# A change to a kernel

A Trainium2 kernel in raw Bass. Each change is traced through the code before it is run; then its result is given, and at the end why.

## The inputs

The reference program's inputs, by name, type and shape:

~~~text
x: float32 [16, 128, 256]
ctx_2048: float32 [16, 128, 256]
g_xattn: float32 [2]
g_ffn: float32 [2]
L0_xattn_Wq: float32 [256, 256]
L0_xattn_bq: float32 [256]
L0_xattn_Wkv: float32 [256, 512]
L0_xattn_bkv: float32 [512]
L0_xattn_Wp: float32 [256, 256]
L0_xattn_bp: float32 [256]
L0_ffn_w_norm: float32 [256]
L0_ffn_w_router: float32 [256, 32]
L0_ffn_w_gate: float32 [32, 256, 176]
L0_ffn_w_up: float32 [32, 256, 176]
L0_ffn_w_down: float32 [32, 176, 256]
L0_ffn_sw_gate: float32 [256, 704]
L0_ffn_sw_up: float32 [256, 704]
L0_ffn_sw_down: float32 [704, 256]
L0_ffn_w_shared_gate: float32 [256, 1]
L1_xattn_time_decay: float32 [256]
L1_xattn_time_first: float32 [256]
L1_ffn_gate_w: float32 [256, 8]
L1_ffn_w_gate: float32 [8, 256, 176]
L1_ffn_w_up: float32 [8, 256, 176]
L1_ffn_w_down: float32 [8, 176, 256]
L1_ffn_sw_gate: float32 [256, 352]
L1_ffn_sw_up: float32 [256, 352]
L1_ffn_sw_down: float32 [352, 256]
~~~

## The kernel

This version passes the check below. Parts that the changes do not touch are left out, as marked.

~~~python
from contextlib import ExitStack, contextmanager
import numpy as np
import concourse.bass as bass
from concourse import mybir
ALU = mybir.AluOpType
ACT = mybir.ActivationFunctionType
AX = mybir.AxisListType
F32 = mybir.dt.float32
BF16 = mybir.dt.bfloat16
F16 = mybir.dt.float16
U8 = mybir.dt.uint8
U16 = mybir.dt.uint16
U32 = mybir.dt.uint32
ds = bass.ds
P = 128
ROUND = 12582912.0
LN_EPS = 1e-5
RMS_EPS = 1e-6
FAR = float(1 << 20)
class Mark:
    def __init__(self, name, rel, loop):
        self.name, self.rel, self.loop = name, rel, loop
class Loop:
    def __init__(self, number, i, n, per, start):
        self.number, self.i, self.n, self.per, self.start, self.open = number, i, n, per, start, True
class Ledger:
    HEAD_START = 1024
    def __init__(self, nc, ctx):
        self.nc = nc
        self.engines = {"pe": nc.tensor, "dve": nc.vector, "act": nc.scalar, "pool": nc.gpsimd, "sp": nc.sync}
        self.sem = {n: ctx.enter_context(nc.semaphore(f"finished_{n}")) for n in ("pe", "dve", "act", "pool")}
        self.count = {n: self.HEAD_START for n in self.sem}
        self.loop = None
        self.loops = 0
        self.seen = {}
        for n in self.sem:
            self.engines[n].sem_inc(self.sem[n], self.HEAD_START)
    def done(self, name, instruction):
        self.count[name] += 1
        instruction.then_inc(self.sem[name], 1)
        return Mark(name, self.count[name], self.loop)
# ... lines 42 to 68 left out
    def run(self, name, after, build):
        self.wait(name, after)
        return self.done(name, build(self.engines[name]))
# ... lines 72 to 84 left out
    def meet(self):
        marks = [Mark(n, self.count[n], None) for n in self.sem]
        for waiter in self.engines:
            self.wait(waiter, marks)
def program(nc, a, out, stop=None):
    x, ctx_in = a["x"], a["ctx_2048"]
    B, T, C = x.shape
    NT = B
    NTOK = NT * T
    H = 16
    HD = C // H
    CK = C // P
    NPAIR = H // 2
    KB = 64
    E0, K0, F0 = a["L0_ffn_w_gate"].shape[0], 4, a["L0_ffn_w_gate"].shape[2]
    CAP = 128
# ... lines 101 to 103 left out
    FC = F0 // 2
    G = 4
    NG = NT // G
    assert T == P and F0 == F1 and CK == 2 and NTOK == 2048
    W_AT, D_AT, ID_AT = C, C + 4, C + 8
    RW = C + 9
    NSUM = NTOK + 512
    dispatched = nc.dram_tensor("dispatched_rows", [E0 * CAP, RW], F32).ap()
    sums = [nc.dram_tensor(f"expert_sums_{k}", [NSUM, C], F32).ap() for k in range(2)]
    NBLOCKS1 = -(-(NTOK * K1 // P + E1) // 8) * 8
    dispatched1 = nc.dram_tensor("dispatched_rows_1", [NBLOCKS1 * P, RW], F32).ap()
    sums1 = [nc.dram_tensor(f"expert_sums_1_{k}", [NSUM, C], F32).ap() for k in range(2)]
    ZEROED = (E0 * CAP + NBLOCKS1 * P + 4 * NSUM) // 512
    with ExitStack() as whole:
        led = Ledger(nc, whole)
        def sem(name):
            return whole.enter_context(nc.semaphore(name))
        def dve(after, build):
            return led.run("dve", after, build)
        def act(after, build):
            return led.run("act", after, build)
        def pool(after, build):
            return led.run("pool", after, build)
        def buffers(stack):
            return lambda name, shape, dt=F32: stack.enter_context(nc.sbuf_tensor(name, shape, dt))
        sb = buffers(whole)
        bank = whole.enter_context(nc.psum_tensor("bank", [P, 8, 512], F32))
        def flat(b0, b1):
            return bank[:, b0:b1, :].rearrange("p b n -> p (b n)")
        def matmuls(after, groups):
            led.wait("pe", after)
            for dst, terms in groups:
                for n, (lhsT, rhs) in enumerate(terms):
                    mm = nc.tensor.matmul(dst, lhsT, rhs, start=(n == 0), stop=(n == len(terms) - 1))
            return led.done("pe", mm)
        def transposes(after, pairs, ident):
            led.wait("pe", after)
            for dst, src in pairs:
                mm = nc.tensor.transpose(dst, src, ident)
            return led.done("pe", mm)
        def previous_iteration(waiter, *names):
            for n in names:
                led.wait(waiter, [Mark(n, led.loop.per[n], led.loop)], back=1)
# ... lines 147 to 165 left out
        before, every = sb("before", [P, P], BF16), sb("every", [P, P], BF16)
# ... lines 167 to 175 left out
        with ExitStack() as attention:
# ... lines 177 to 183 left out
            with ExitStack() as prepare:
# ... lines 185 to 199 left out
                def fetch_tokens(g):
                    nc.sync.dma_start(x_sb[:, g * G:(g + 1) * G, :], xr[:, g * G:(g + 1) * G, :]).then_inc(s_x[g], 16)
                    nc.scalar.dma_start(ctx_sb[:, g * G:(g + 1) * G, :], cr[:, g * G:(g + 1) * G, :]).then_inc(s_ctx[g], 16)
# ... lines 203 to 243 left out
                def tile_stats(t, ready):
                    return dve(ready, lambda e: e.bn_stats(stats[:, t, :], x_sb[:, t, :]))
                def layer_stats(m, t0=0, t1=NT):
                    led.wait("dve", [m])
                    for t in range(t0, t1):
                        m = dve([], lambda e: e.bn_aggr(mv[:, t, :], stats[:, t, :]))
                    m = act([m, m_eps], lambda e: e.activation(std[:, t0:t1], mv[:, t0:t1, 1], ACT.Sqrt, bias=eps_ln[:], scale=1.0))
                    m = dve([m], lambda e: e.reciprocal(rstd[:, t0:t1], std[:, t0:t1]))
                    return dve([m], lambda e: e.scalar_tensor_tensor(nmr[:, t0:t1], mv[:, t0:t1, 0], -1.0, rstd[:, t0:t1], ALU.mult, ALU.mult))
                def first_stats(t0, t1):
                    for t in range(t0, t1):
                        if t % G == 0:
                            nc.vector.wait_ge(s_x[t // G], 16)
                        m = tile_stats(t, [])
                    return layer_stats(m, t0, t1)
# ... lines 259 to 264 left out
                M = {}
                def turned_in(src, banks, after):
                    return transposes(after, [(flat(*banks)[:, (c * G + k) * P:(c * G + k + 1) * P], src[:, k, c * P:(c + 1) * P])
                                              for c in range(CK) for k in range(G)], ident[:])
                def project(m_in, srcT, w, c0, bias, banks):
                    return matmuls(m_in, [(flat(*banks)[:, k * C:(k + 1) * C],
                                           [(ones_row[:], bias[:])] + [(srcT[:, c, k * P:(k + 1) * P], w[:, c, c0:c0 + C]) for c in range(CK)])
                                          for k in range(G)])
# ... lines 273 to 283 left out
                def q_products(g):
                    M["q product", g] = project([M["x turned", g], M.get(("q read", g - 1))], xnT, wq, 0, bq_row, (2, 4))
                def k_products(g):
                    cT = ctxT[:, :, g * G * P:(g + 1) * G * P]
                    M["k product", g] = project([M["c turned", g], M.get(("k read", g - 1))], cT, wkv, 0, bk_row, (4, 6))
                def v_products(g):
                    cT = ctxT[:, :, g * G * P:(g + 1) * G * P]
                    m = matmuls([], [(bank[:, c, :], [(wkv[:, k, C + c * P:C + (c + 1) * P], cT[:, k, :]) for k in range(CK)]) for c in range(CK)])
                    for c in range(CK):
                        M["v out", g] = act([m], lambda e: e.activation(vT[:, c, g * G * P:(g + 1) * G * P], bank[:, c, :], ACT.Identity,
                                                                        bias=bv[:, c:c + 1], scale=1.0))
                def value_maxima(g):
                    M["v max", g] = dve([M["v out", g]], lambda e: e.tensor_reduce(vmax[:, :, g], vT[:, :, g * G * P:(g + 1) * G * P], AX.X, ALU.max,
                                                                                   apply_absolute_value=True))
                def quantise(m_in, banks, premult, sc, rc, y):
                    src = flat(*banks).rearrange("p (t h d) -> p (t h) d", t=G, h=H)
                    m = dve([m_in], lambda e: e.tensor_reduce(rc, src, AX.X, ALU.max, apply_absolute_value=True))
                    m_s = dve([m], lambda e: e.tensor_scalar(sc, rc, premult / 127.0, 1e-8, ALU.mult, ALU.max))
                    m = dve([m_s], lambda e: e.reciprocal(rc, sc))
                    if premult != 1.0:
                        m = dve([m], lambda e: e.tensor_scalar(rc, rc, premult, None, ALU.mult))
                    m_y = dve([m], lambda e: e.tensor_tensor(y, src, rc.unsqueeze(2).broadcast_to([P, G * H, HD]), ALU.mult))
                    m = dve([m_y], lambda e: e.tensor_scalar(y, y, 127.0, -127.0, ALU.min, ALU.max))
                    return m_s, m_y, m
                def heads(buffer):
                    return buffer[:].rearrange("p t (h d) -> p (t h) d", h=H)
                def thirds(buffer, r):
                    return buffer[:, :, :, r * HD:(r + 1) * HD].rearrange("p t h d -> p (t h) d")
                def quantise_q(g):
                    sc = sq_all[:, g * G * H:(g + 1) * G * H]
                    m_s, M["q read", g], m = quantise(M["q product", g], (2, 4), 0.25, sc, small[:, 0, :], heads(y1))
                    pool([m_s], lambda e: e.tensor_scalar(nsq_all[:, g * G * H:(g + 1) * G * H], sc, -1.0, None, ALU.mult))
                    m = dve([m, M.get(("q thrice", g - 1))], lambda e: e.tensor_scalar(qint[:], y1[:], ROUND, -ROUND, ALU.add, ALU.add))
                    led.wait("act", [m, M.get(("q back", g - 1, 3))])
                    for r in range(3):
                        M["q thrice", g] = act([], lambda e: e.copy(thirds(qrep, r), heads(qint)))
                def quantise_k(g):
                    sc = small[:, 1, :]
                    _, M["k read", g], m = quantise(M["k product", g], (4, 6), 1.0, sc, small[:, 2, :], heads(y2))
                    m = dve([m], lambda e: e.tensor_scalar(y2[:], y2[:], ROUND, -ROUND, ALU.add, ALU.add))
                    m = dve([m], lambda e: e.tensor_tensor(heads(y2), heads(y2), sc.unsqueeze(2).broadcast_to([P, G * H, HD]), ALU.mult))
                    m = act([m, M.get(("k turn", g - 1, 3))], lambda e: e.copy(thirds(ksplit, 0), heads(y2)))
                    m = dve([m], lambda e: e.tensor_tensor(heads(y2), heads(y2), thirds(ksplit, 0), ALU.subtract))
                    m = act([m], lambda e: e.copy(thirds(ksplit, 1), heads(y2)))
                    M["k split", g] = dve([m], lambda e: e.tensor_tensor(thirds(ksplit, 2), heads(y2), thirds(ksplit, 1), ALU.subtract))
                def turn_back(what, g, m_in, src, put):
                    for k in range(G):
                        view = bank[:, 6 + k % 2, :].bitcast(BF16)
                        m = transposes([m_in, M.get("bank free %d" % (k % 2))],
                                       [(view[:, p * P:(p + 1) * P], src[:, k, 2 * p:2 * p + 2, :].rearrange("p h d -> p (h d)"))
                                        for p in range(NPAIR)], ident_b[:])
                        M[what + " turn", g, k] = m
                        M[what + " back", g, k] = M["bank free %d" % (k % 2)] = put(g, k, m, view.rearrange("p (a n) -> p a n", a=NPAIR))
                def put_q(g, k, m, view):
                    return act([m], lambda e: e.copy(qT_all[:, :, (g * G + k) * P:(g * G + k + 1) * P], view))
                def put_k(g, k, m, view):
                    first = g * G * P + (k // 2) * 2 * P + k % 2
                    return dve([m], lambda e: e.tensor_copy(kT[:, :, first:first + 2 * P - 1:2], view))
# ... lines 342 to 386 left out
            NBLOCK = NTOK // 512
            NHEAD = NT * H
            NBLK = NHEAD * NBLOCK
            NUNIT = 2 * NHEAD
# ... lines 391 to 394 left out
            LEAD, BEHIND = 6 * NBLOCK, 5
# ... lines 396 to 404 left out
            def half(n):
                return slice(KB * (n % 2), KB * (n % 2) + KB)
            def last_reduction(block):
                return 2 * (block // 3) + (1 if block % 3 == 2 else 0)
            NRED = last_reduction(NBLK - 1) + 1
# ... lines 410 to 458 left out
            EARLY, AHEAD = 5, 10
            NPIECE = 3 * EARLY + 1
# ... lines 461 to 463 left out
            def turned_bank(h):
                return bank[:, 0 if h == 0 else (2 * h - 1) % 3, :]
            def product_bank(h):
                return bank[:, (2 * h + 2) % 3, :]
            def turn_attention(pe, h):
                pe.wait_ge(s_max, NRED)
                pe.wait_ge(s_ofree, 2 * (h + 1))
                if h == 2:
                    pe.wait_ge(s_aT, 1)
                if h >= 3:
                    pe.wait_ge(s_res, h - 2)
                for c in range(CK):
                    for k in range(2):
                        mm = pe.transpose(turned_bank(h)[:, (2 * c + k) * P:(2 * c + k + 1) * P], attn[:, 2 * h + k, c * P:(c + 1) * P], ident[:])
                mm.then_inc(s_att, 1)
            def project_tile(pe, h, k):
                if k == 0:
                    pe.wait_ge(s_aT, h + 1)
                for c in range(CK):
                    mm = pe.matmul(product_bank(h)[:, k * C:(k + 1) * C], aT[:, h % 2, c, k * P:(k + 1) * P], wp[:, c, :],
                                   start=(c == 0), stop=(c == CK - 1))
                if k == 1:
                    mm.then_inc(s_prod, 1)
            def take_turned(ve, h):
                ve.wait_ge(s_att, h + 1)
                ve.tensor_copy(aT[:, h % 2, :, :].rearrange("p c n -> p (c n)"), turned_bank(h)).then_inc(s_aT, 1)
            def add_projected(ve, h):
                two = x_sb[:, 2 * h:2 * h + 2, :].rearrange("p t c -> p (t c)")
                ve.wait_ge(s_prod, h + 1)
                ve.scalar_tensor_tensor(two, product_bank(h), tgates[:, 0:1], two, ALU.mult, ALU.add).then_inc(s_res, 1)
            def token_stats(ve, g):
                ve.wait_ge(s_res, 2 * g + 2)
                for t in range(g * G, (g + 1) * G):
                    i = ve.bn_stats(stats[:, t, :], x_sb[:, t, :])
                i.then_inc(s_bn, 1)
                ve.wait_ge(s_bn, g + 1)
                for t in range(g * G, (g + 1) * G):
                    i = ve.bn_aggr(mv[:, t, :], stats[:, t, :])
                i.then_inc(s_st, 1)
            def early_projection(pe, piece, u):
                if u < NUNIT - AHEAD or piece == NPIECE:
                    return piece
                h, part = divmod(piece + 2, 3)
                if piece == 0:
                    turn_attention(pe, 0)
                elif part == 0:
                    turn_attention(pe, h)
                else:
                    project_tile(pe, h - 1, part - 1)
                return piece + 1
# ... lines 514 to 530 left out
            def finish_tile(ve, t):
                ve.wait_ge(s_rn, t + 1)
                ve.reciprocal(rnorm[:, t % 2, :], rnorm[:, t % 2, :]).then_inc(s_rnv, 1)
                ve.wait_ge(s_rnv, t + 1)
                ve.wait_ge(s_val, H * (t + 1))
                ve.tensor_tensor(attn[:, t, :].rearrange("p (h d) -> p h d", h=H),
                                 bank[:, 7, 0:C].rearrange("p (h d) -> p h d", h=H),
                                 rnorm[:, t % 2, :].unsqueeze(2).broadcast_to([P, H, HD]), ALU.mult).then_inc(s_ofree, 1)
# ... lines 539 to 571 left out
            def pad_queries(sp, t):
                for parity in range(2):
                    rows = slice(KB * parity, KB * parity + KB)
                    sp.dma_start(query2[rows, t % 2, parity:H:2, :], qT_all[rows, :, t * P:(t + 1) * P]).then_inc(s_q2[t % 2], 16)
# ... lines 576 to 589 left out
            def make_biases(po, i):
                n0, k = group_of[i]
                sh = shift[:, n0:n0 + k]
                po.wait_ge(s_shift, i + 1)
                po.tensor_tensor(sh, sh, nsq_all[:, n0:n0 + k], ALU.mult).then_inc(s_scaled, 1)
                po.wait_ge(s_scaled, i + 1)
                po.tensor_scalar(bias[:, n0:n0 + k], sh, LN255, None, ALU.add).then_inc(s_bias, 1)
# ... lines 597 to 637 left out
        def load(s, dst, src):
            nc.sync.dma_start(dst, src).then_inc(s, 16)
        def silu_times_up(after, rhs, gate_w, up_w, widths, hT, sil, free):
            mh = None
            for c, w in enumerate(widths):
                b = free["n"] % 2
                free["n"] += 1
                mg = matmuls(after + [free["gate", b]], [(bank[0:w, b, :], [(gate_w(c, k), rhs(k)) for k in range(CK)])])
                mu = matmuls([free["up", b]], [(bank[0:w, 2 + b, :], [(up_w(c, k), rhs(k)) for k in range(CK)])])
                ms = act([mg, free["up", b]], lambda e: e.activation(sil[0:w, b, :], bank[0:w, b, :], ACT.Silu))
                mh = dve([ms, mu, free["hidden"]], lambda e: e.tensor_tensor(hT[0:w, c, :], sil[0:w, b, :], bank[0:w, 2 + b, :], ALU.mult))
                free["gate", b], free["up", b] = ms, mh
            return mh
        def nothing_read():
            return {("gate", 0): None, ("gate", 1): None, ("up", 0): None, ("up", 1): None, "hidden": None, "n": 0}
        def top_experts(sr, logits, E, K, tag, ready):
            pr = sr(tag + "pr", [P, NT, E])
# ... lines 655 to 738 left out
        def dispatch(s_done, dest, K, rows, target, m_d):
            led.wait("pool", m_d)
            for t in range(NT):
                for k in range(K):
                    nc.gpsimd.indirect_dma_start(out=target, out_offset=bass.IndirectOffsetOnAxis(ap=dest[:, t, k:k + 1], axis=0),
                                                 in_=rows[:, t, :], in_offset=None, bounds_check=target.shape[0] - 1,
                                                 oob_is_err=False).then_inc(s_done, 16)
# ... lines 746 to 760 left out
        def expert_buffers(stack, tag):
            s_ = buffers(stack)
            return (s_(tag + "erow", [P, 8, RW]), s_(tag + "erowT", [P, 2, CK * P]), s_(tag + "esil", [P, 2, F0]), s_(tag + "eh", [P, 2, F0]),
                    s_(tag + "ehT", [FC, 2, 2 * P]), s_(tag + "yrow", [P, 4, C]))
        def expert_stage(tag, stack, nblocks, K, source, sums, weights, own_buffers, load_weights=None, before_rows=None, before_tensor=None, beside=None):
# ... lines 766 to 777 left out
            def added_by(block):
                return s_add[block % 2], 16 * (block // 2 + 1)
# ... lines 780 to 793 left out
            def expert_tensor(pe):
                def turn_rows(b):
                    pe.wait_ge(s_row[b % SLOTS], 16 * (b // SLOTS + 1))
                    if b >= 1:
                        pe.wait_ge(s_rowsT, b)
                    for c in range(CK):
                        mm = pe.transpose(bank[:, 0, c * P:(c + 1) * P], erow[:, b % SLOTS, c * P:(c + 1) * P], ident[:])
                    mm.then_inc(s_turned, 1)
                def hidden(b):
                    gate_up, _ = weights(b)
                    pe.wait_ge(s_rowsT, b + 1)
                    if b >= 2:
                        pe.wait_ge(s_h, b - 1)
                    for c in range(CK):
                        mm = pe.matmul(bank[:, 1 + b % 2, 0:F2], erowT[:, b % 2, c * P:(c + 1) * P], gate_up(c), start=(c == 0), stop=(c == CK - 1))
                    mm.then_inc(s_hid, 1)
                def turn_hidden(b):
                    pe.wait_ge(s_h, b + 1)
                    if b >= 1:
                        pe.wait_ge(s_hT, b)
                    for c in range(2):
                        mm = pe.transpose(bank[0:FC, 3, c * P:(c + 1) * P], eh[:, b % 2, c * FC:(c + 1) * FC], ident[:])
                    mm.then_inc(s_hturn, 1)
                def answer(b):
                    _, down = weights(b)
                    pe.wait_ge(s_hT, b + 1)
                    if b >= 2:
                        pe.wait_ge(s_y, b - 1)
                    for c in range(2):
                        mm = pe.matmul(bank[:, 4 + b % 2, 0:C], ehT[:, b % 2, c * P:(c + 1) * P], down(c), start=(c == 0), stop=(c == 1))
                    mm.then_inc(s_ans, 1)
# ... lines 825 to 827 left out
                for i in range(nblocks + 2):
                    if i + 1 < nblocks:
                        turn_rows(i + 1)
                    if i < nblocks:
                        hidden(i)
                    if 0 <= i - 1 < nblocks:
                        turn_hidden(i - 1)
# ... lines 835 to 839 left out
                def copy_rows(b):
                    ac.wait_ge(s_turned, b + 1)
                    if b >= 2:
                        ac.wait_ge(s_hid, b - 1)
                    ac.activation(erowT[:, b % 2, :], bank[:, 0, 0:CK * P], ACT.Copy).then_inc(s_rowsT, 1)
# ... lines 845 to 926 left out
        WID0 = [P] * (FS0 // P) + ([FS0 % P] if FS0 % P else [])
        NW0 = len(WID0)
        full = FS0 // P * P
        WSLOTS = 8
# ... lines 931 to 939 left out
        s_gate, s_up, s_silu, s_mul = sem("shared_gates_ready"), sem("shared_ups_ready"), sem("shared_silu_ready"), sem("shared_hidden_ready")
        s_down, s_share0 = sem("shared_answers_ready"), sem("shared_answers_added")
        s_sg, s_sge = sem("shared_weight_steps"), sem("shared_weight_exponentials")
        s_sum, s_upd = sem("expert_sums_joined"), sem("expert_sums_added")
        with ExitStack() as ffn:
            sf = buffers(ffn)
            rows0 = sf("rows0", [P, NT, RW])
            hT = sf("hT", [P, 2, NW0, 512])
            swd = sf("swd", [P, NW0, C])
            wgu = sf("wgu", [P, WSLOTS, CK, 2, F0])
            wdn = attn[:].rearrange("p (s u) c -> p s u c", u=2)[0:FC, 0:WSLOTS]
            sgate = sf("sgate", [P, NT])
            s_ew = [sem(f"expert_weights_loaded_{k}") for k in range(WSLOTS)]
            def load_expert(sp, e):
                k = e % WSLOTS
                sp.dma_start(wgu[:, k, :, 0, :], a["L0_ffn_w_gate"][e].rearrange("(c p) n -> p c n", p=P)).then_inc(s_ew[k], 16)
                sp.dma_start(wgu[:, k, :, 1, :], a["L0_ffn_w_up"][e].rearrange("(c p) n -> p c n", p=P)).then_inc(s_ew[k], 16)
                sp.dma_start(wdn[:, k, :, :], a["L0_ffn_w_down"][e].rearrange("(c p) n -> p c n", p=FC)).then_inc(s_ew[k], 16)
            def shared_down(pe, g, b0):
                pe.wait_ge(s_mul, NW0 * (g + 1))
                for k in range(G):
                    for c, w in enumerate(WID0):
                        mm = pe.matmul(flat(b0, b0 + 2)[:, k * C:(k + 1) * C], hT[0:w, g % 2, c, k * P:(k + 1) * P], swd[0:w, c, :],
                                       start=(c == 0), stop=(c == NW0 - 1))
                mm.then_inc(s_down, 1)
            def add_shared(ve, g, b0):
                ve.wait_ge(s_down, g + 1)
                ve.wait_ge(s_keep, G * (g + 1))
                for k in range(G):
                    t = g * G + k
                    ve.scalar_tensor_tensor(x_sb[:, t, :], flat(b0, b0 + 2)[:, k * C:(k + 1) * C], sgate[:, t:t + 1], x_sb[:, t, :],
                                            ALU.mult, ALU.add).then_inc(s_share0, 1)
            with ExitStack() as routing:
                sr = buffers(routing)
# ... lines 974 to 988 left out
                TOP, DEST = 10, 8
                def tiles(g):
                    return slice(g * G, (g + 1) * G)
                def front_sync(sp):
                    sp.wait_ge(s_ofree, NT)
                    sp.dma_start(swg[:], a["L0_ffn_sw_gate"].rearrange("(c p) n -> p c n", p=P)).then_inc(s_w0, 16)
                    sp.dma_start(swu[:], a["L0_ffn_sw_up"].rearrange("(c p) n -> p c n", p=P)).then_inc(s_w0, 16)
                    sp.dma_start(swd[:, 0:FS0 // P, :], a["L0_ffn_sw_down"][0:full, :].rearrange("(c p) n -> p c n", p=P)).then_inc(s_w0, 16)
                    sp.dma_start(swd[0:FS0 - full, FS0 // P, :], a["L0_ffn_sw_down"][full:, :]).then_inc(s_w0, 16)
                    sp.wait_ge(s_att, NT // 2)
                    for e in range(WSLOTS):
                        load_expert(sp, e)
                def turn_rows0(pe, g):
                    pe.wait_ge(s_row0, G * (g + 1))
                    if g == 0:
                        pe.wait_ge(s_exp, NUNIT)
                    else:
                        pe.wait_ge(s_xTa, g)
                        pe.wait_ge(s_xTv, g)
                    for c in range(CK):
                        for k in range(G):
                            mm = pe.transpose(bank[:, 3 + c, k * P:(k + 1) * P], rows0[:, g * G + k, c * P:(c + 1) * P], ident[:])
                    mm.then_inc(s_xt, 1)
                def router_products(pe, g):
                    pe.wait_ge(s_xTa, g + 1)
                    pe.wait_ge(s_xTv, g + 1)
                    if g == 0:
                        pe.wait_ge(s_wn, 48)
                    else:
                        pe.wait_ge(s_lc, g)
                    for k in range(G):
                        for c in range(CK):
                            mm = pe.matmul(bank[:, 5, k * (E0 + 1):(k + 1) * (E0 + 1)], xT[:, c, (g * G + k) * P:(g * G + k + 1) * P], wrt[:, c, :],
                                           start=(c == 0), stop=(c == CK - 1))
                    mm.then_inc(s_lg, 1)
                def count_places(pe, g):
                    pe.wait_ge(s_top, TOP * g + 8)
                    if g > 0:
                        pe.wait_ge(s_dest, DEST * (g - 1) + 2)
                    place = bank[:, 6, 0:G * E0].rearrange("p (t e) -> p t e", e=E0)
                    pe.matmul(place, before[:], mask[:, tiles(g), :], start=True, stop=False)
                    if g > 0:
                        pe.matmul(place, every[:], carry[:, g, :].unsqueeze(1).broadcast_to([P, G, E0]), start=False, stop=False)
                    for k in range(G - 1):
                        mm = pe.matmul(place[:, k + 1:, :], every[:], mask[:, g * G + k, :].unsqueeze(1).broadcast_to([P, G - 1 - k, E0]),
                                       start=False, stop=(k == G - 2))
                    mm.then_inc(s_place, 1)
                def gate_bank(n):
                    return bank[:, 6 if n >= 3 * NW0 else n % 2, :]
                def up_bank(n):
                    return bank[:, 7 if n >= 3 * NW0 or n % 2 == 0 else 2, :]
                def gate_and_up(pe, g, c):
                    n, w = g * NW0 + c, WID0[c]
                    held = 1 if n > 3 * NW0 else 2
                    if n == 0:
                        pe.wait_ge(s_w0, 64)
                        pe.wait_ge(s_res, 2 * NG)
                    if c == 0:
                        pe.wait_ge(s_xTa, g + 1)
                        pe.wait_ge(s_xTv, g + 1)
                    if n >= 2:
                        pe.wait_ge(s_silu, n - held + 1)
                    for k in range(CK):
                        mm = pe.matmul(gate_bank(n)[0:w, :], swg[:, k, c * P:c * P + w], xT[:, k, g * G * P:(g + 1) * G * P], start=(k == 0), stop=(k == CK - 1))
                    mm.then_inc(s_gate, 1)
                    if n >= 2:
                        pe.wait_ge(s_mul, n - held + 1)
                    for k in range(CK):
                        mm = pe.matmul(up_bank(n)[0:w, :], swu[:, k, c * P:c * P + w], xT[:, k, g * G * P:(g + 1) * G * P], start=(k == 0), stop=(k == CK - 1))
                    mm.then_inc(s_up, 1)
                def front_tensor(pe):
                    turn_attention(pe, 6)
                    project_tile(pe, 5, 0)
                    project_tile(pe, 5, 1)
                    turn_attention(pe, 7)
                    project_tile(pe, 6, 0)
                    project_tile(pe, 6, 1)
                    project_tile(pe, 7, 0)
                    project_tile(pe, 7, 1)
                    turn_rows0(pe, 0)
                    router_products(pe, 0)
                    gate_and_up(pe, 0, 0)
                    turn_rows0(pe, 1)
                    router_products(pe, 1)
                    gate_and_up(pe, 0, 1)
                    count_places(pe, 0)
                    gate_and_up(pe, 0, 2)
                    turn_rows0(pe, 2)
                    gate_and_up(pe, 0, 3)
                    router_products(pe, 2)
                    gate_and_up(pe, 0, 4)
                    count_places(pe, 1)
                    gate_and_up(pe, 0, 5)
                    turn_rows0(pe, 3)
                    gate_and_up(pe, 1, 0)
                    router_products(pe, 3)
                    gate_and_up(pe, 1, 1)
                    count_places(pe, 2)
                    gate_and_up(pe, 1, 2)
                    gate_and_up(pe, 1, 3)
                    gate_and_up(pe, 1, 4)
                    count_places(pe, 3)
                    gate_and_up(pe, 1, 5)
                    shared_down(pe, 0, 3)
                    for c in range(NW0):
                        gate_and_up(pe, 2, c)
                    pe.wait_ge(s_lc, NG)
                    pe.wait_ge(s_dest, DEST * (NG - 1) + 2)
                    shared_down(pe, 1, 5)
                def invert(ve, g):
                    ve.wait_ge(s_root, 2 * g + 2)
                    ve.reciprocal(inv[:, :, tiles(g)], roots[:, :, tiles(g)]).then_inc(s_inv, 1)
                def centre_rows(ve, g):
                    if g == 0:
                        ve.wait_ge(s_wn, 48)
                    for t in range(g * G, (g + 1) * G):
                        ve.scalar_tensor_tensor(rows0[:, t, 0:C], x_sb[:, t, :], mv[:, t, 0:1], wn[:], ALU.subtract, ALU.mult).then_inc(s_cen, 1)
                def take_half(ve, g):
                    ve.wait_ge(s_xt, g + 1)
                    ve.tensor_copy(xT[:, 1, g * G * P:(g + 1) * G * P], bank[:, 4, :]).then_inc(s_xTv, 1)
                def shift_logits(ve, g):
                    lg = logits[:, tiles(g), 0:E0]
                    ve.wait_ge(s_lc, g + 1)
                    ve.tensor_reduce(most[:, tiles(g)], lg, AX.X, ALU.max).then_inc(s_shift0, 1)
                    ve.wait_ge(s_shift0, 2 * g + 1)
                    ve.tensor_tensor(pr[:, tiles(g), :], lg, most[:, tiles(g)].unsqueeze(2).broadcast_to([P, G, E0]), ALU.subtract).then_inc(s_shift0, 1)
                def choose(ve, g):
                    n = TOP * g
                    p = pr[:, tiles(g), :]
                    ve.wait_ge(s_ex, g + 1)
                    ve.tensor_reduce(total[:, tiles(g)], p, AX.X, ALU.add).then_inc(s_top, 1)
                    ve.wait_ge(s_top, n + 1)
                    ve.reciprocal(total[:, tiles(g)], total[:, tiles(g)]).then_inc(s_top, 1)
                    ve.wait_ge(s_top, n + 2)
                    ve.tensor_tensor(p, p, total[:, tiles(g)].unsqueeze(2).broadcast_to([P, G, E0]), ALU.mult).then_inc(s_top, 1)
                    ve.wait_ge(s_top, n + 3)
                    for t in range(g * G, (g + 1) * G):
                        i = ve.max(top8[:, t, :], pr[:, t, :])
                    i.then_inc(s_top, 1)
                    ve.wait_ge(s_top, n + 4)
                    for t in range(g * G, (g + 1) * G):
                        i = ve.max_index(idx8[:, t, :], top8[:, t, :], pr[:, t, :])
                    i.then_inc(s_top, 1)
                    ve.wait_ge(s_top, n + 5)
                    ve.tensor_copy(idxf[:, tiles(g), :], idx8[:, tiles(g), 0:K0]).then_inc(s_top, 1)
                    ve.wait_ge(s_top, n + 6)
                    ve.tensor_tensor(hot[:].rearrange("p t k e -> p (t k) e"), ramp[:].unsqueeze(1).broadcast_to([P, G * K0, E0]),
                                     idxf[:, tiles(g), :].rearrange("p t k -> p (t k)").unsqueeze(2).broadcast_to([P, G * K0, E0]),
                                     ALU.is_equal).then_inc(s_top, 1)
                    ve.wait_ge(s_top, n + 7)
                    with nc.allow_low_precision(reason="counts up to 16 are exact in bfloat16"):
                        ve.tensor_reduce(mask[:, tiles(g), :], hot[:].rearrange("p t k e -> p t e k"), AX.X, ALU.add).then_inc(s_top, 1)
                        ve.wait_ge(s_top, n + 8)
                        if g + 1 < NG:
                            tally = added_up[:] if g > 0 else carry[:, 1, :]
                            ve.tensor_reduce(tally, mask[:, tiles(g), :].rearrange("p t e -> p e t"), AX.X, ALU.add).then_inc(s_top, 1)
                            if g > 0:
                                ve.wait_ge(s_top, n + 9)
                                ve.tensor_tensor(carry[:, g + 1, :], carry[:, g, :], added_up[:], ALU.add).then_inc(s_top, 1)
                            else:
                                ve.sem_inc(s_top, 1)
                def destinations(ve, g):
                    n = DEST * g
                    place = bank[:, 6, 0:G * E0].rearrange("p (t e) -> p t e", e=E0)
                    ve.wait_ge(s_place, g + 1)
                    ve.tensor_scalar(far[:], place, float(CAP), FAR, ALU.is_ge, ALU.mult).then_inc(s_dest, 1)
                    ve.tensor_tensor(slot[:], place, first0[:].unsqueeze(1).broadcast_to([P, G, E0]), ALU.add).then_inc(s_dest, 1)
                    ve.wait_ge(s_dest, n + 2)
                    ve.tensor_tensor(slot[:], slot[:], far[:], ALU.add).then_inc(s_dest, 1)
                    ve.wait_ge(s_dest, n + 3)
                    ve.tensor_tensor(picked[:], hot[:], slot[:].unsqueeze(2).broadcast_to([P, G, K0, E0]), ALU.mult).then_inc(s_dest, 1)
                    ve.wait_ge(s_dest, n + 4)
                    ve.tensor_reduce(destf[:, tiles(g), :], picked[:], AX.X, ALU.add).then_inc(s_dest, 1)
                    ve.wait_ge(s_dest, n + 5)
                    ve.tensor_copy(rows0[:, tiles(g), D_AT:D_AT + K0], destf[:, tiles(g), :]).then_inc(s_dest, 1)
                    ve.tensor_copy(put[:, tiles(g), :], destf[:, tiles(g), :]).then_inc(s_dest, 1)
                    ve.tensor_copy(rows0[:, tiles(g), W_AT:W_AT + K0], top8[:, tiles(g), 0:K0]).then_inc(s_dest, 1)
                def hidden(ve, g, c):
                    n, w = g * NW0 + c, WID0[c]
                    ve.wait_ge(s_silu, n + 1)
                    ve.wait_ge(s_up, n + 1)
                    if g >= 2 and c == 0:
                        ve.wait_ge(s_down, g - 1)
                    ve.tensor_tensor(hT[0:w, g % 2, c, :], sil[0:w, n % 2, :], up_bank(n)[0:w, :], ALU.mult).then_inc(s_mul, 1)
                def shared_weights(ve):
                    ve.wait_ge(s_sge, 1)
                    ve.tensor_scalar(sgate[:], sgate[:], 1.0, None, ALU.add).then_inc(s_sg, 1)
                    ve.wait_ge(s_sg, 2)
                    ve.reciprocal(sgate[:], sgate[:]).then_inc(s_sg, 1)
                    ve.wait_ge(s_sg, 3)
                    ve.tensor_scalar(sgate[:], sgate[:], tgates[:, 2:3], None, ALU.mult).then_inc(s_sg, 1)
                    ve.wait_ge(s_sg, 4)
                def front_vector(ve):
                    finish_tile(ve, NT - 1)
                    take_turned(ve, 6)
                    add_projected(ve, 5)
                    take_turned(ve, 7)
                    invert(ve, 0)
                    centre_rows(ve, 0)
                    add_projected(ve, 6)
                    invert(ve, 1)
                    centre_rows(ve, 1)
                    add_projected(ve, 7)
                    take_half(ve, 0)
                    token_stats(ve, 2)
                    shift_logits(ve, 0)
                    token_stats(ve, 3)
                    choose(ve, 0)
                    take_half(ve, 1)
                    hidden(ve, 0, 0)
                    invert(ve, 2)
                    centre_rows(ve, 2)
                    shift_logits(ve, 1)
                    hidden(ve, 0, 1)
                    destinations(ve, 0)
                    choose(ve, 1)
                    hidden(ve, 0, 2)
                    take_half(ve, 2)
                    invert(ve, 3)
                    centre_rows(ve, 3)
                    hidden(ve, 0, 3)
                    shift_logits(ve, 2)
                    destinations(ve, 1)
                    hidden(ve, 0, 4)
                    choose(ve, 2)
                    hidden(ve, 0, 5)
                    take_half(ve, 3)
                    hidden(ve, 1, 0)
                    shift_logits(ve, 3)
                    ve.wait_ge(s_lc, NG)
                    ve.tensor_scalar(sgate[:], logits[:, :, E0], -1.0, 87.0, ALU.mult, ALU.min).then_inc(s_sg, 1)
                    hidden(ve, 1, 1)
                    destinations(ve, 2)
                    hidden(ve, 1, 2)
                    choose(ve, 3)
                    hidden(ve, 1, 3)
                    hidden(ve, 1, 4)
                    destinations(ve, 3)
                    hidden(ve, 1, 5)
                    shared_weights(ve)
                    add_shared(ve, 0, 3)
                    for c in range(NW0):
                        hidden(ve, 2, c)
                    add_shared(ve, 1, 5)
                def take_roots(ac, g):
                    ac.wait_ge(s_st, g + 1)
                    ac.activation(roots[:, 0, tiles(g)], mv[:, tiles(g), 1], ACT.Sqrt, bias=eps_both[:], scale=1.0 + RMS_EPS).then_inc(s_root, 1)
                    ac.activation(roots[:, 1, tiles(g)], mv[:, tiles(g), 1], ACT.Sqrt, bias=eps_ln[:], scale=1.0).then_inc(s_root, 1)
                def scale_rows(ac, g):
                    ac.wait_ge(s_inv, g + 1)
                    for t in range(g * G, (g + 1) * G):
                        ac.wait_ge(s_cen, t + 1)
                        ac.activation(rows0[:, t, 0:C], rows0[:, t, 0:C], ACT.Copy, scale=inv[:, 0, t:t + 1]).then_inc(s_row0, 1)
                def keep_rows(ac, g):
                    ac.wait_ge(s_coef, 4 * (g + 1))
                    for t in range(g * G, (g + 1) * G):
                        ac.activation(x_sb[:, t, :], x_sb[:, t, :], ACT.Identity, bias=keep[:, 2, t:t + 1], scale=keep[:, 1, t:t + 1]).then_inc(s_keep, 1)
                def copy_half(ac, g):
                    ac.wait_ge(s_xt, g + 1)
                    ac.copy(xT[:, 0, g * G * P:(g + 1) * G * P], bank[:, 3, :]).then_inc(s_xTa, 1)
                def copy_logits(ac, g):
                    ac.wait_ge(s_lg, g + 1)
                    ac.copy(logits[:, tiles(g), :], bank[:, 5, 0:G * (E0 + 1)].rearrange("p (k n) -> p k n", k=G)).then_inc(s_lc, 1)
                def exponentials(ac, g):
                    ac.wait_ge(s_shift0, 2 * g + 2)
                    ac.activation(pr[:, tiles(g), :], pr[:, tiles(g), :], ACT.Exp).then_inc(s_ex, 1)
                def silu(ac, g, c):
                    n, w = g * NW0 + c, WID0[c]
                    ac.wait_ge(s_gate, n + 1)
                    if n >= 2:
                        ac.wait_ge(s_mul, n - 1)
                    ac.activation(sil[0:w, n % 2, :], gate_bank(n)[0:w, :], ACT.Silu).then_inc(s_silu, 1)
                def front_scalar(ac):
                    take_roots(ac, 0)
                    take_roots(ac, 1)
                    scale_rows(ac, 0)
                    scale_rows(ac, 1)
                    copy_half(ac, 0)
                    take_roots(ac, 2)
                    copy_logits(ac, 0)
                    exponentials(ac, 0)
                    copy_half(ac, 1)
                    silu(ac, 0, 0)
                    take_roots(ac, 3)
                    scale_rows(ac, 2)
                    copy_logits(ac, 1)
                    exponentials(ac, 1)
                    silu(ac, 0, 1)
                    silu(ac, 0, 2)
                    copy_half(ac, 2)
                    scale_rows(ac, 3)
                    silu(ac, 0, 3)
                    copy_logits(ac, 2)
                    exponentials(ac, 2)
                    silu(ac, 0, 4)
                    silu(ac, 0, 5)
                    copy_half(ac, 3)
                    silu(ac, 1, 0)
                    copy_logits(ac, 3)
                    exponentials(ac, 3)
                    ac.wait_ge(s_sg, 1)
                    ac.activation(sgate[:], sgate[:], ACT.Exp).then_inc(s_sge, 1)
                    for c in range(1, NW0):
                        silu(ac, 1, c)
                        if c <= NG:
                            keep_rows(ac, c - 1)
                    for c in range(NW0):
                        silu(ac, 2, c)
                def keep_factors(po, g):
                    n, t = 4 * g, tiles(g)
                    po.wait_ge(s_inv, g + 1)
                    po.tensor_scalar(keep[:, 0, t], inv[:, 1, t], tgates[:, 2:3], None, ALU.mult).then_inc(s_coef, 1)
                    po.wait_ge(s_coef, n + 1)
                    po.tensor_scalar(keep[:, 1, t], keep[:, 0, t], 1.0, None, ALU.add).then_inc(s_coef, 1)
                    po.tensor_tensor(keep[:, 2, t], mv[:, t, 0], keep[:, 0, t], ALU.mult).then_inc(s_coef, 1)
                    po.wait_ge(s_coef, n + 3)
                    po.tensor_scalar(keep[:, 2, t], keep[:, 2, t], -1.0, None, ALU.mult).then_inc(s_coef, 1)
                def dispatch0(po, g):
                    po.wait_ge(s_dest, DEST * (g + 1))
                    po.wait_ge(s_row0, G * (g + 1))
                    for t in range(g * G, (g + 1) * G):
                        for k in range(K0):
                            po.indirect_dma_start(out=dispatched, out_offset=bass.IndirectOffsetOnAxis(ap=put[:, t, k:k + 1], axis=0),
                                                  in_=rows0[:, t, :], in_offset=None, bounds_check=E0 * CAP - 1,
                                                  oob_is_err=False).then_inc(s_scatter, 16)
                def front_pool(po):
                    po.wait_ge(s_ofree, NT)
                    po.iota(rows0[:, :, ID_AT].bitcast(U32), pattern=[[P, NT]], base=0, channel_multiplier=1).then_inc(s_ids, 1)
                    keep_factors(po, 0)
                    keep_factors(po, 1)
                    keep_factors(po, 2)
                    po.wait_ge(s_zero, 16 * ZEROED)
                    po.wait_ge(s_ids, 1)
                    dispatch0(po, 0)
                    keep_factors(po, 3)
                    for g in range(1, NG):
                        dispatch0(po, g)
                front_tensor(nc.tensor)
                front_vector(nc.vector)
                front_scalar(nc.scalar)
                front_sync(nc.sync)
                front_pool(nc.gpsimd)
                def weights0(b):
                    nc.tensor.wait_ge(s_ew[b % WSLOTS], 48 * (b // WSLOTS + 1))
                    return (lambda c: wgu[:, b % WSLOTS, c, :, :].rearrange("p u n -> p (u n)")), (lambda c: wdn[:, b % WSLOTS, c, :])
                def load_later(sp, b):
                    if b >= WSLOTS:
                        load_expert(sp, b)
                def rows_dispatched(sp):
                    sp.wait_ge(s_scatter, 16 * NT * K0)
                    sp.wait_ge(s_xt, NG)
                def shared_in_banks(pe):
                    pe.wait_ge(s_mul, 3 * NW0)
                    pe.wait_ge(s_share0, 2 * G)
                BESIDE = {2 + 5 * c: c for c in range(NW0)}
                def last_gate_and_up(pe, i):
                    if i in BESIDE:
                        gate_and_up(pe, 3, BESIDE[i])
                def last_silu(ac, i):
                    if i in BESIDE:
                        silu(ac, 3, BESIDE[i])
                def last_hidden(ve, i):
                    if i in BESIDE:
                        hidden(ve, 3, BESIDE[i])
                own0 = (rows0[:, 0:8, :], xT[:, 1, 0:512].rearrange("p (b n) -> p b n", b=2),
                        xT[:, 0, 1024:1024 + 2 * F0].rearrange("p (b n) -> p b n", b=2), xT[:, 1, 1024:1024 + 2 * F0].rearrange("p (b n) -> p b n", b=2),
                        xT[0:FC, 1, 512:1024].rearrange("p (b n) -> p b n", b=2), xT[:, 0, 0:1024].rearrange("p (b n) -> p b n", b=4))
                s_h0, added0 = expert_stage("x0_", routing, E0, K0, dispatched, sums, weights0, own0, load_later, rows_dispatched, shared_in_banks,
                                            (last_gate_and_up, last_silu, last_hidden))
            with ExitStack() as joining:
                got = buffers(joining)("got", [P, 2, NT, C])
                s_got = [sem(f"sums_fetched_{g}") for g in range(NG)]
                def tokens(table, g):
                    return table[g * G * P:(g + 1) * G * P, :].rearrange("(t p) c -> p t c", p=P)
                def join_sync(sp):
                    sp.wait_ge(*added0(E0 - 2))
                    sp.wait_ge(*added0(E0 - 1))
                    for g in range(NG):
                        for k in range(2):
                            sp.dma_start(got[:, k, tiles(g), :], tokens(sums[k], g)).then_inc(s_got[g], 16)
                def join_tensor(pe):
                    shared_down(pe, 2, 6)
                    pe.wait_ge(s_h0, E0)
                    shared_down(pe, 3, 1)
                def join_vector(ve):
                    add_shared(ve, 2, 6)
                    add_shared(ve, 3, 1)
                    for g in range(NG):
                        ve.wait_ge(s_got[g], 32)
                        ve.tensor_tensor(got[:, 0, tiles(g), :], got[:, 0, tiles(g), :], got[:, 1, tiles(g), :], ALU.add).then_inc(s_sum, 1)
                        ve.wait_ge(s_share0, G * NG)
                        ve.wait_ge(s_sum, g + 1)
                        ve.scalar_tensor_tensor(x_sb[:, tiles(g), :], got[:, 0, tiles(g), :], tgates[:, 2:3], x_sb[:, tiles(g), :],
                                                ALU.mult, ALU.add).then_inc(s_upd, 1)
                join_tensor(nc.tensor)
# ... lines 1384 to 1391 left out
        def normalised(rows, m_stats):
            led.wait("dve", [m_stats])
            def make(g):
                for t in range(g * G, (g + 1) * G):
                    m = dve([], lambda e: e.tensor_scalar(rows[:, t, 0:C], x_sb[:, t, :], rstd[:, t:t + 1], nmr[:, t:t + 1], ALU.mult, ALU.add))
                return m
            return make
# ... lines 1399 to 1474 left out
            def shared1(i, before_acc=(), between=None):
                return shared_block(i, xT1, lambda c, k: v1g[:, k, c * P:c * P + WID1[c]], lambda c, k: v1u[:, k, c * P:c * P + WID1[c]],
                                    lambda c: v1d[0:WID1[c], c, :], WID1, hT1, sil1, acc1, None, list(before_acc), between)
# ... lines 1478 to 1506 left out
                def weights1(b):
                    r = nc.tensor.value_load(owner[0:1, b:b + 1], min_val=0, max_val=E1 - 1)
                    return (lambda c: w1gu[:, r, c, :]), (lambda c: w1d[:, r, c, :])
# ... lines 1510 to 1514 left out
                def store(t, m):
                    led.wait("sp", [m])
                    nc.sync.dma_start(outr[:, t:t + G, :], x_sb[:, t:t + G, :]).then_inc(s_out, 16)
# ... lines 1518 to 1520 left out
def kernel(**inputs):
# ... lines 1522 to 1526 left out
    for name, value in inputs.items():
        arrays[f"in_{name}"] = _np.ascontiguousarray(value)
        args[name] = nc.dram_tensor(f"in_{name}", arrays[f"in_{name}"].shape, mybir.dt.from_np(arrays[f"in_{name}"].dtype),
                                    kind="ExternalInput").ap()
    result = nc.dram_tensor("result", inputs["x"].shape, F32, kind="ExternalOutput").ap()
# ... lines 1532 to 1534 left out
~~~

## The check

Each version is built for the chip and then run in the instruction-level simulator with its race detector on. The run must end, and the outputs must be finite and agree with the reference within bounds. A version can fail by a data race, a semaphore race, a deadlock, NaN or inf, wrong values, a read of memory that it has not written, or a refusal by the build. The simulator fills memory that was never written with NaN and refuses most reads of bytes that still belong to an earlier tile.

## Change 1, to the kernel above

~~~diff
--- before.py
+++ after.py
@@ -1060,18 +1060,18 @@
                     turn_attention(pe, 6)
                     project_tile(pe, 5, 0)
                     project_tile(pe, 5, 1)
+                    turn_rows0(pe, 0)
                     turn_attention(pe, 7)
+                    router_products(pe, 0)
                     project_tile(pe, 6, 0)
                     project_tile(pe, 6, 1)
                     project_tile(pe, 7, 0)
                     project_tile(pe, 7, 1)
-                    turn_rows0(pe, 0)
-                    router_products(pe, 0)
+                    count_places(pe, 0)
                     gate_and_up(pe, 0, 0)
                     turn_rows0(pe, 1)
+                    gate_and_up(pe, 0, 1)
                     router_products(pe, 1)
-                    gate_and_up(pe, 0, 1)
-                    count_places(pe, 0)
                     gate_and_up(pe, 0, 2)
                     turn_rows0(pe, 2)
                     gate_and_up(pe, 0, 3)
@@ -1095,6 +1095,9 @@
                     pe.wait_ge(s_lc, NG)
                     pe.wait_ge(s_dest, DEST * (NG - 1) + 2)
                     shared_down(pe, 1, 5)
+                    pe.wait_ge(s_share0, 2 * G)
+                    gate_and_up(pe, 3, 0)
+                    gate_and_up(pe, 3, 1)
                 def invert(ve, g):
                     ve.wait_ge(s_root, 2 * g + 2)
                     ve.reciprocal(inv[:, :, tiles(g)], roots[:, :, tiles(g)]).then_inc(s_inv, 1)
@@ -1179,28 +1182,28 @@
                     ve.tensor_scalar(sgate[:], sgate[:], tgates[:, 2:3], None, ALU.mult).then_inc(s_sg, 1)
                     ve.wait_ge(s_sg, 4)
                 def front_vector(ve):
+                    invert(ve, 0)
+                    centre_rows(ve, 0)
                     finish_tile(ve, NT - 1)
                     take_turned(ve, 6)
                     add_projected(ve, 5)
+                    take_half(ve, 0)
                     take_turned(ve, 7)
-                    invert(ve, 0)
-                    centre_rows(ve, 0)
+                    shift_logits(ve, 0)
                     add_projected(ve, 6)
                     invert(ve, 1)
                     centre_rows(ve, 1)
+                    choose(ve, 0)
                     add_projected(ve, 7)
-                    take_half(ve, 0)
                     token_stats(ve, 2)
-                    shift_logits(ve, 0)
+                    take_half(ve, 1)
+                    destinations(ve, 0)
                     token_stats(ve, 3)
-                    choose(ve, 0)
-                    take_half(ve, 1)
+                    shift_logits(ve, 1)
                     hidden(ve, 0, 0)
                     invert(ve, 2)
                     centre_rows(ve, 2)
-                    shift_logits(ve, 1)
                     hidden(ve, 0, 1)
-                    destinations(ve, 0)
                     choose(ve, 1)
                     hidden(ve, 0, 2)
                     take_half(ve, 2)
@@ -1230,6 +1233,8 @@
                     for c in range(NW0):
                         hidden(ve, 2, c)
                     add_shared(ve, 1, 5)
+                    hidden(ve, 3, 0)
+                    hidden(ve, 3, 1)
                 def take_roots(ac, g):
                     ac.wait_ge(s_st, g + 1)
                     ac.activation(roots[:, 0, tiles(g)], mv[:, tiles(g), 1], ACT.Sqrt, bias=eps_both[:], scale=1.0 + RMS_EPS).then_inc(s_root, 1)
@@ -1262,12 +1267,12 @@
                     take_roots(ac, 0)
                     take_roots(ac, 1)
                     scale_rows(ac, 0)
-                    scale_rows(ac, 1)
                     copy_half(ac, 0)
-                    take_roots(ac, 2)
                     copy_logits(ac, 0)
                     exponentials(ac, 0)
+                    scale_rows(ac, 1)
                     copy_half(ac, 1)
+                    take_roots(ac, 2)
                     silu(ac, 0, 0)
                     take_roots(ac, 3)
                     scale_rows(ac, 2)
@@ -1294,6 +1299,8 @@
                             keep_rows(ac, c - 1)
                     for c in range(NW0):
                         silu(ac, 2, c)
+                    silu(ac, 3, 0)
+                    silu(ac, 3, 1)
                 def keep_factors(po, g):
                     n, t = 4 * g, tiles(g)
                     po.wait_ge(s_inv, g + 1)
@@ -1340,7 +1347,7 @@
                 def shared_in_banks(pe):
                     pe.wait_ge(s_mul, 3 * NW0)
                     pe.wait_ge(s_share0, 2 * G)
-                BESIDE = {2 + 5 * c: c for c in range(NW0)}
+                BESIDE = {3 + 7 * (c - 2): c for c in range(2, NW0)}
                 def last_gate_and_up(pe, i):
                     if i in BESIDE:
                         gate_and_up(pe, 3, BESIDE[i])
~~~

### Trace

1. Hunks in order.
- PE front: `turn_rows0(0)` (banks 3 and 4) moves before `turn_attention(7)`. `router_products(0)` (bank 5) moves before `project_tile(6)`, and `count_places(0)` (bank 6) before `gate_and_up(0,0)`. `gate_and_up(0,1)` moves before `router_products(1)`.
- PE tail: a wait on `s_share0` 8, then `gate_and_up(3,0)` and `(3,1)`, banks 6 and 7.
- DVE front: `invert(0)` and `centre_rows(0)` go before `finish_tile(15)`. `take_half(0)`, `shift_logits(0)`, `choose(0)`, `take_half(1)`, `destinations(0)` and `shift_logits(1)` all go earlier. Tail: `hidden(3,0)` and `(3,1)`.
- ACT front: `scale_rows(1)` goes after `exponentials(0)`, `take_roots(2)` after `copy_half(1)`. Tail: two silus.
- `BESIDE` becomes c=2..5 at i=3, 10, 17, 24.

2. PE start. `turned_bank(6)`=2, `turned_bank(7)`=1; `product_bank` of 5, 6, 7 = 0, 2, 1. Does `turn_rows0(0)` touch these? It writes 3 and 4 after `s_exp >= NUNIT`. `turn_attention(7)` writes bank 1, last read by `add_projected(4)`, covered by `s_res >= 5`. `project_tile(6)` writes bank 2 after `s_aT >= 7`. The banks are disjoint or covered.

3. DVE start. `invert(0)` waits `s_root >= 2` from `take_roots(0)`, which follows the attention work on ACT's strict FIFO. `centre_rows(0)` then writes `rows0` before `finish_tile(15)` has raised `s_ofree` to 16, while the pool and sync fronts wait for that value. Could `rows0` cover an attention buffer still in use? The allocations at lines 177-183 are left out, as is the issuer of `s_wn`; this stays open as a possible fault.

4. First group traced across engines. ACT: roots 0 and 1, `scale_rows(0)` (`s_inv` 1, `s_cen` 4), `copy_half(0)` on `s_xt` 1. DVE: `finish_tile(15)`, `take_turned(6)`, `add_projected(5)` on `s_prod` 6, then `take_half(0)` gives `s_xTv` 1. PE: `turn_attention(7)` on `s_ofree` 16, then `router_products(0)` gives `s_lg` 1. ACT `copy_logits(0)` gives `s_lc` 1; DVE `shift_logits(0)` gives `s_shift0` 2; `exponentials(0)` gives `s_ex` 1. DVE `add_projected(6)`, `invert(1)` (`s_inv` 2), `centre_rows(1)` (`s_cen` 8), `choose(0)` (`s_top` 10), `add_projected(7)` (`s_res` 8). Subject to step 3, every wait here has an earlier supplier.

5. Second group. PE: `count_places(0)` on `s_top` 8; `gate_and_up(0,0)` on `s_res` 8; `turn_rows0(1)` on `s_row0` 8, supplied by `scale_rows(1)`. DVE: `token_stats(2)` gives `s_st` 3, `take_half(1)` gives `s_xTv` 2, `destinations(0)` passes on `s_place` 1, `token_stats(3)` gives `s_st` 4. PE: `gate_and_up(0,1)` needs no n>=2 wait, and `router_products(1)` gives `s_lg` 2 once `s_xTa` is 2.

6. Next on DVE is the moved `shift_logits(ve, 1)`, whose first wait is `ve.wait_ge(s_lc, g + 1)`, so 2. Who gives 2? Only `copy_logits(ac, 1)`. ACT's changed order is `copy_half(1)`, `take_roots(2)`, `silu(0,0)`, `take_roots(3)`, `scale_rows(2)`, `copy_logits(1)`. `scale_rows(2)` begins with `ac.wait_ge(s_inv, g + 1)`, so 3.

7. Who raises `s_inv` to 3? `invert` adds one per call, and groups 0 and 1 have made it 2. `invert(ve, 2)` stands after `shift_logits(ve, 1)` and `hidden(ve, 0, 0)` on DVE. Also `s_cen` 9 needs `centre_rows(2)`, later still. DVE therefore waits for ACT's `copy_logits(1)`, and ACT waits for DVE's `invert(2)`. Before the change `invert(2)` and `centre_rows(2)` preceded `shift_logits(1)`, so the ring is new.

8. Can another engine break it? Pool's `keep_factors` only waits on `s_inv`; PE increments neither semaphore. Both front programs are printed in full, and each engine's waits block its own stream. The cycle is schedule-independent.

9. Tail. `gate_and_up(3,0)` has n=18=3*NW0, held 2: `s_silu` 17 and `s_mul` 17. (3,1) has held 1: 19 and 19, fed by the new silu and hidden calls. `hidden(3,0)` waits `s_down` 2, given by `shared_down(1)`. Bank 6 was read by `add_shared(1,5)`, covered by `s_share0` 8. The tail's order is sound, but execution does not reach it.

10. Weighing: the `rows0` overlay is possible only and rests on unseen allocations. The ring `s_lc` 2 / `s_inv` 3 is certain on every schedule that reaches it. The forecast is a deadlock between the vector and scalar queues in group 1's logits.

Verdict before the run: it deadlocks (chance of passing: 3 in 100).

### Result

The version deadlocked.

~~~text
DeadlockException: Deadlock detected!
simulate(): machine quiescent with 19 timeline(s) still parked — deadlock:
  Core 0: DVE waits for ACT, ACT waits for DVE.
  The program has branches, so an instruction said to be still to come may never run.
  Core 0: DVE is stuck at I-14903 (TensorReduce, kernel.py:1115): logits_copied (Sem154) is 1 and must be >= 2. ACT I-15177 (TensorCopy, kernel.py:1256) would add 1, but comes 5 instructions after I-15168, where ACT is stuck; 2 more instructions would add to it.
  Core 0: AC
~~~

## Trying a fix

Steps 6 and 7 found this ring. I-14903 is the reduction in `shift_logits(ve, 1)`, waiting on `logits_copied` at 1 of 2. I-15177 is `copy_logits(ac, 1)`, five instructions past I-15168, which fits `scale_rows(ac, 2)`. The message is cut after that. Moving `scale_rows(ac, 2)` behind `exponentials(ac, 1)` keeps the early logits.

~~~diff
--- before.py
+++ after.py
@@ -1276,7 +1276,7 @@
                     silu(ac, 0, 0)
                     take_roots(ac, 3)
-                    scale_rows(ac, 2)
                     copy_logits(ac, 1)
                     exponentials(ac, 1)
+                    scale_rows(ac, 2)
                     silu(ac, 0, 1)
                     silu(ac, 0, 2)
~~~

`copy_logits(ac, 1)` now needs only `router_products(pe, 1)`, whose suppliers are all earlier. DVE passes `shift_logits(ve, 1)` and `hidden(ve, 0, 0)`, then `invert(ve, 2)` and `centre_rows(ve, 2)` feed the moved scaling. `silu(ac, 0, 1)` still precedes `hidden(ve, 0, 1)`. Counts and buffers stay the same. The remaining risks are the early write of `rows0` over attention memory and the untested tail with its new `BESIDE` places. Chance of passing: 77 in 100.

The patched version passed the check.

The pass confirms that no ring is left and that nothing behind it fails the check; the patched version was not run on a chip. The patch cures the fault and keeps every hunk. It puts `exponentials(ac, 1)` ahead of group 2's scaling, which waits for a later vector call anyway. Moving `shift_logits(ve, 1)` behind `centre_rows(ve, 2)` would also open this ring by the printed waits, but it was not run and takes back part of the change. The early `rows0` write is not proven alone.

## Why change 1 failed

An engine's waits hold up everything behind them in its own stream, so two queues must not each place the other's supplier behind a blocked wait. The rule comes from the code's waits, plus the Trainium skill's PSUM page, where ScalarE and VectorE queues are strict FIFO.

Before the change, `invert(ve, 2)` and `centre_rows(ve, 2)` stood ahead of `shift_logits(ve, 1)`, so `scale_rows(ac, 2)` ahead of `copy_logits(ac, 1)` was safe.

On a chip. It would hang too: the skill's page on debugging hangs lists unsatisfiable waits as a cause.

The trace in hindsight. The forecast was right. Steps 6 and 7 decided it, and both hold. The message confirms the `s_lc` half and that DVE and ACT wait for each other. The `s_inv` half rests on the code, and the passing run bears it out, since only the scalar order changed.

Step 3 rested on left-out allocations. The patched version keeps `centre_rows(ve, 0)` before `finish_tile(ve, NT - 1)` and passed, so the checker finds no fault there; the chip side stays unsettled. The step 9 tail also stands in the patched version, which ran through it.

To carry over. When calls are reordered on one in-order engine's queue, take each moved wait and follow its supplier's queue back. Any wait ahead of that supplier must not need, directly or through other queues, an increment that the moved call now precedes.
